# A change to a kernel

A Trainium2 kernel in raw Bass. Each change is traced through the code before it is run; then its result is given, and at the end why.

## The inputs

From the reference program:

~~~python
kernel_name = 'mk_gnn_resnorm_d4_gnn_r8_4827f5'
~~~

The reference program's inputs, by name, type and shape:

~~~text
x: float32 [1250, 768]
src: int32 [20000]
dst: int32 [20000]
edge_type_34: int32 [20000]
edge_weight1: float32 [20000, 1]
L0_gnn_W_ah: float32 [768, 768]
L0_gnn_b_ah: float32 [768]
L0_gnn_W0: float32 [768, 768]
L0_gnn_a_src0: float32 [4, 192]
L0_gnn_a_dst0: float32 [4, 192]
L0_gnn_b0: float32 [768]
L0_gnn_W1: float32 [768, 768]
L0_gnn_a_src1: float32 [4, 192]
L0_gnn_a_dst1: float32 [4, 192]
L0_gnn_b1: float32 [768]
L0_gnn_W2: float32 [768, 768]
L0_gnn_a_src2: float32 [4, 192]
L0_gnn_a_dst2: float32 [4, 192]
L0_gnn_b2: float32 [768]
L0_gnn_W_out: float32 [2304, 768]
L0_gnn_b_out: float32 [768]
L1_gnn_W: float32 [768, 768]
L1_gnn_b: float32 [768]
L2_gnn_W: float32 [64, 64]
L2_gnn_attn_l: float32 [1, 12, 64]
L2_gnn_attn_r: float32 [1, 12, 64]
L2_gnn_W_res: float32 [64, 64]
L3_gnn_W_rel: float32 [34, 768, 768]
L3_gnn_W_root: float32 [768, 768]
L3_gnn_b_rgcn: float32 [768]
L3_gnn_W_gcn: float32 [768, 768]
L3_gnn_b_gcn: float32 [768]
~~~

## The kernel

This version passes the check below. Parts that the changes do not touch are left out, as marked.

~~~python
from contextlib import ExitStack, contextmanager
import concourse.bass as bass
from concourse import mybir
F32 = mybir.dt.float32
F32R = mybir.dt.float32r
BF16 = mybir.dt.bfloat16
I32 = mybir.dt.int32
U16 = mybir.dt.uint16
ALU = mybir.AluOpType
ACT = mybir.ActivationFunctionType
AX = mybir.AxisListType.X
P = 128
N = 1250
NT = (N + P - 1) // P
NP = NT * P
D = 768
KC = D // P
HALF = D // 2
E = 20000
EP, ET = 125, 160
R = 34
RT = (E + R * (P - 1)) // P + 1
# ... lines 23 to 29 left out
EPS_LN = 1e-5
TINY = 1e-16
WORK = 5 * KC * D
WAYS = 8
class Steps:
    def __init__(self, eng, sem, carrier=None):
        self.eng, self.sem, self.base, self.k, self.carrier = eng, sem, 0, 0, carrier
    def __call__(self, ins):
        ins.then_inc(self.sem, 1)
        self.k += 1
        self.eng.wait_ge(self.sem, self.base + self.k)
    def count(self, ins):
        ins.then_inc(self.sem, 1)
        self.k += 1
    def wait(self):
        self.eng.wait_ge(self.sem, self.base + self.k)
    def carry(self):
        self.eng.sem_inc(self.carrier, 1)
    @contextmanager
    def loop(self, times, per):
        start = self.base + self.k
        with self.eng.Fori(0, times) as i:
            self.base, self.k = start + i * per, 0
            yield i
            assert self.k == per, (self.k, per)
        self.base, self.k = start + times * per, 0
def build(nc, a, out):
    ctx = ExitStack()
    with ctx:
        def sb(name, shape, dt=F32):
            return ctx.enter_context(nc.sbuf_tensor(name, shape, dt))
        def sem(name):
            return ctx.enter_context(nc.semaphore(name))
        def dram(name, shape, dt=F32):
            return nc.dram_tensor(name, shape, dt, kind="Internal").ap()
        xa_d = dram("xa_d", (NP, D))
        h_d = [dram(f"feat{l}_d", (NP, D + 4)) for l in range(3)]
        gat_d = [dram(f"gat{l}_d", (NP, D)) for l in range(3)]
# ... lines 68 to 74 stand in the diff
        relrec_d = dram("relrec_d", (P * RT, 2), I32)
        dstrec_d = dram("dstrec_d", (P * BT, REC))
        inv_d = dram("inv_d", (NP * R, 1))
        lrow_d = dram("lrow_d", (24 * NT, P))
        shift_d = dram("shift_d", (12, 3, NP), BF16)
        cnt = sb("cnt", [P, NT * NP], U16)
        ct = sb("ct", [P, NT * CW], U16)
        ident = sb("ident", [P, P])
# ... lines 83 to 89 left out
        end_rel = sb("end_rel", [1, R + 2], I32)
# ... lines 91 to 94 left out
        with nc.sbuf_tensor("mask1", [P, NT * NP], BF16) as mask1, nc.sbuf_tensor("work", [P, WORK], F32) as work, \
             nc.sbuf_tensor("hbuf", [P, NT * (D + 12)], F32) as hbuf:
            pass
        with nc.sbuf_tensor("xsplit7", [P, 8 * D], F32R) as xsplit7:
# ... lines 99 to 102 left out
        wplain = sb("wplain", [P, KC * D])
        hsplit = sb("hsplit", [P, NT * (D + 12)], F32R)
        ps = ctx.enter_context(nc.psum_tensor("ps", [P, 8, 512], F32))
# ... lines 106 to 109 left out
        mask2v = ct[:, :].bitcast(BF16).rearrange("p (j n) -> p j n", j=NT)
        drec3 = drec[:, :].rearrange("p (k c) -> p k c", c=REC)
        class Carve:
            def __init__(self, region, size):
                self.region, self.size, self.at = region, size, 0
            def __call__(self, n, dt=F32, parts=P):
                w = n if dt in (F32, I32) else (n + 1) // 2
                v = self.region[0:parts, self.at:self.at + w]
                self.at += w
                assert self.at <= self.size, self.at
                return v if dt is F32 else v.bitcast(dt)
        def tile_rows(j):
            return N - j * P if isinstance(j, int) and j == NT - 1 else P
        def halves(v):
            return v.rearrange("p (a n) -> p a n", a=2)
        met = sem("met")
        meetings = {}
        def meet(eng):
            meetings[eng] = meetings.get(eng, 0) + 1
            eng.drain().then_inc(met, 1)
            eng.wait_ge(met, 5 * meetings[eng])
        dve_step, act_step, pool_step = sem("dve_step"), sem("act_step"), sem("pool_step")
        dve_carrier, pool_carrier = sem("dve_carrier"), sem("pool_carrier")
        dense_sems = {n: sem("dense_" + n) for n in ("w_in0", "w_in1", "turned", "taken", "product", "emptied")}
# ... lines 134 to 140 stand in the diff
                self.rows, self.w, self.K = rows, weights, len(rows)
                self.w_at, self.rows_at, self.xt_at = w_at, rows_at, xt_at
                self.bias, self.bias_at = bias, bias_at
                self.pick = f"w_in{dense_counts['stages'] % 2}"
                dense_counts["stages"] += 1
                self.w_in, self.rows_in = dense_sems[self.pick], dense_sems["rows_in"]
                self.turned = dense_sems["turned"]
                self.taken = dense_sems["taken"]
                self.product = dense_sems["product"]
# ... lines 150 to 156 stand in the diff
                self.all_products = dense_counts["product"]
            def weight(self, c):
                return self.w_at[c // KC][:, c % KC, :] if isinstance(self.w_at, list) else self.w_at[:, c, :]
            def load(self, sp, parts=None):
                for r in range(self.K) if parts is None else parts:
                    sp.dma_start(self.w_at[r] if isinstance(self.w_at, list) else self.w_at[:, r * KC:(r + 1) * KC, :],
                                 self.w[r].rearrange("(c p) n -> p c n", p=P)).then_inc(self.w_in, 16)
                if self.bias is not None and (parts is None or 1 in parts):
                    sp.dma_start(self.bias_at, self.bias.rearrange("(a n) -> a n", a=1)).then_inc(self.w_in, 16)
            def load_piece(self, sp, c):
                sp.dma_start(self.w_at[:, c, :], self.w[0][c * P:(c + 1) * P, :]).then_inc(self.w_in, 16)
            def stream_tile(self, sp, j, u, rows=None):
                n = rows or tile_rows(j)
                sp.wait_ge(self.turned, self.b["turned"] + self.K * (j + 1))
                for r in range(self.K):
                    sp.dma_start(self.rows_at[0:n, u, r, :], self.rows[r][bass.ds(j * P, n), :]).then_inc(self.rows_in[u], 16)
                if self.beside is not None:
                    sp.wait_ge(self.emptied, self.b["emptied"] + j + 1)
                    sp.dma_start(self.beside[1][0:n, u, :], self.beside[0][bass.ds(j * P, n), :]).then_inc(self.beside[2][u], 16)
# ... lines 176 to 185 left out
            def multiply(self, pe):
                K = self.K
                pe.wait_ge(self.turned, self.b["turned"] + 0)
                pe.wait_ge(self.product, self.b["product"])
                pe.sem_inc(self.turned, 2 * K)
                pe.sem_inc(self.product, 2)
                pe.wait_ge(self.w_in, self.b[self.pick] + 16 * (K * self.pieces + (self.bias is not None)))
                def turn(i, u, r):
                    q = K * u + r
                    if r == 0:
                        pe.wait_ge(self.rows_in[u], self.b["rows_in"] + 16 * K * (i + 1))
                    if K > 1 and q >= 2:
                        pe.wait_ge(self.taken, self.b["taken"] + 2 * K * i + q - 1)
                    for c in range(KC):
                        last = pe.transpose(ps[:, 2 * (q % 2) + c // 3, (c % 3) * P:(c % 3 + 1) * P],
                                            self.rows_at[:, u, r, c * P:(c + 1) * P], ident[:, :])
                    last.then_inc(self.turned, 1)
                def times(i, u):
                    j = 2 * i + u
                    pe.wait_ge(self.taken, self.b["taken"] + K * (j + 1))
                    pe.wait_ge(self.emptied, self.b["emptied"] + j + 1)
# ... lines 207 to 224 left out
                    last.then_inc(self.product, 1)
                if K == 1:
# ... lines 227 to 232 left out
                    for u in range(2):
                        times(NT // 2 - 1, u)
                else:
                    with pe.Fori(0, NT // 2) as i:
                        for u in range(2):
# ... lines 238 to 243 stand in the diff
                pe.sem_inc(self.turned, 2)
                pe.sem_inc(self.product, 2)
                def turn(j):
                    pe.wait_ge(self.rows_in[j % 2], self.b["rows_in"] + 16 * (j // 2 + 1))
                    for c in range(KC):
                        last = pe.transpose(ps[:, c // 3, (c % 3) * P:(c % 3 + 1) * P], self.rows_at[:, j % 2, 0, c * P:(c + 1) * P],
                                            ident[:, :])
                    last.then_inc(self.turned, 1)
                def times(j):
                    pe.wait_ge(self.emptied, self.b["emptied"] + j + 2)
                    for h in range(2):
                        o = ps[:, 2 + h, 0:HALF]
                        for c in range(KC):
                            last = pe.matmul(o, self.xt_at[:, j % 2, c, :], self.weight(c)[:, h * HALF:(h + 1) * HALF],
                                             start=(c == 0), stop=(c == KC - 1 and self.bias is None))
                        if self.bias is not None:
                            last = pe.matmul(o, ones[0:1, :], self.bias_at[:, h * HALF:(h + 1) * HALF], start=False, stop=True)
                    last.then_inc(self.product, 1)
                turn(0)
                pe.wait_ge(self.w_in, self.b[self.pick] + 16 * (1 + (self.bias is not None)))
                for j in range(NT):
                    pe.wait_ge(self.taken, self.b["taken"] + j + 1)
# ... lines 266 to 269 left out
            def take(self, act, i, u, col=None, step=None):
                K, j = self.K, 2 * i + u
                act.wait_ge(self.product, self.b["product"] + j + 1)
                for r in range(K):
                    q = K * u + r
                    act.wait_ge(self.turned, self.b["turned"] + 2 * K + 2 * K * i + q + 1)
                    if col is None:
                        ins = act.activation(self.xt_at[:, u, r * KC:(r + 1) * KC, :].rearrange("p (a b) n -> p a (b n)", a=2),
                                             ps[:, 0:2, 0:HALF] if self.single else ps[:, 2 * (q % 2):2 * (q % 2) + 2, 0:HALF], ACT.Copy)
                    else:
                        for c in range(KC):
                            ins = act.activation(self.xt_at[:, u, r * KC + c, :],
                                                 ps[:, 2 * (q % 2) + c // 3, (c % 3) * P:(c % 3 + 1) * P],
                                                 ACT.Relu, bias=col[:, r * KC + c:r * KC + c + 1])
                    if self.split is not None and col is None:
                        ins = act.activation(halves(self.split[2][:, u, :]), ps[:, 2 * (q % 2):2 * (q % 2) + 2, 0:HALF], ACT.Copy)
                    elif self.split is not None:
                        step(ins)
                        ins = act.activation(self.split[2][:, u, :], self.xt_at[:, u].rearrange("p c n -> p (c n)"), ACT.Copy)
                    ins.then_inc(self.taken, 1)
            def split_weights(self, v, step):
                whi, wlo, _, _, (s_w, _), n = self.split
                w = self.w_at.rearrange("p c n -> p (c n)")
                v.wait_ge(self.w_in, self.b[self.pick] + 16)
# ... lines 294 to 296 left out
            def low_rows(self, v, i, u):
                _, _, xhi, xlo, (_, s_x), n = self.split
                v.wait_ge(self.taken, self.b["taken"] + 2 * i + u + 1)
                v.wait_ge(self.product, self.b["product"] + 2 * i + u + 1)
                v.tensor_tensor(xlo[:, u, :], self.xt_at[:, u].rearrange("p c n -> p (c n)"), xhi[:, u, :].bitcast(F32), ALU.subtract)\
                 .then_inc(s_x, 1)
            def take_and_empty(self, act, loop, per, empty, before=None):
                for u in range(2):
                    self.take(act, 0, u)
                with loop(NT // 2 - 1, per) as i:
                    if before is not None:
                        before(i + 1)
                    for u in range(2):
                        empty(2 * i + u, u, i)
                        self.take(act, i + 1, u)
                for u in range(2):
                    empty(NT - 2 + u, u, NT // 2 - 1)
            def psum(self, u):
                if self.single:
                    return ps[:, 2:4, 0:HALF]
                return ps[:, 4 + 2 * u:6 + 2 * u, 0:HALF]
        norm_var, norm_root = sem("norm_var"), sem("norm_root")
        class Norm:
            used = 0
            def __init__(self):
                self.var, self.root = norm_var, norm_root
                self.b = NT * Norm.used
                Norm.used += 1
            def vector(self, v, step, z, j):
                st = small[:, 0:12].rearrange("p (a n) -> p a n", a=2)
                mv = small[:, 12:14]
                step.count(v.bn_stats(st[:, 0, :], z[:, 0:HALF]))
                step(v.bn_stats(st[:, 1, :], z[:, HALF:D]))
                step.carry()
                step(v.bn_aggr(mv, st))
                v.tensor_scalar(small[:, 14:15], mv[:, 1:2], EPS_LN, None, ALU.add).then_inc(self.var, 1)
                v.wait_ge(self.root, self.b + j + 1)
                step(v.reciprocal(small[:, 16:17], small[:, 15:16]))
                step(v.tensor_scalar(z, z, mv[:, 0:1], small[:, 16:17], ALU.subtract, ALU.mult))
            def scalar(self, act, j):
                act.wait_ge(self.var, self.b + j + 1)
                act.activation(small[:, 15:16], small[:, 14:15], ACT.Sqrt).then_inc(self.root, 1)
            VSTEPS = 5
# ... lines 340 to 459 left out
        def dve_phase1(v, step):
            v.wait_ge(s_edges, 48)
            v.wait_ge(s_const, 2)
            src, dst, typ = (edges[:, k, :] for k in range(3))
# ... lines 464 to 472 left out
            for g, b0, nb, _, _, _ in PREFIX:
                key = rec[:, :, 2] if g == 0 else fbuf[:, 1, :]
# ... lines 475 to 572 left out
        def scatter(g, which):
            before = 0 if which == 1 else 16 * (ET // WAYS)
# ... lines 575 to 667 left out
        def act_phase3(act):
            def row(j, u):
                act.wait_ge(s_cturn, j + 1)
                act.wait_ge(s_rused, j + 1)
                act.activation(crow[:, u, :], ct[:, bass.ds(j * CW, NP)], ACT.Copy).then_inc(s_row, 1)
            def turned(j, u):
# ... lines 674 to 688 left out
            act.activation(dinv[:, :], deg, ACT.Sqrt).then_inc(s_root, 1)
# ... lines 690 to 695 left out
        def act_lr_rows(act, n, lrt):
            act.wait_ge(att_sems[0][0], n)
            act.activation(lrt[0:12 * NT, :], ps[0:12 * NT, 7, 0:2 * P], ACT.Copy).then_inc(att_sems[0][1], 1)
# ... lines 699 to 709 left out
        class Attention:
            H, CUTS = 12, [(0, 418), (418, 834), (834, N)]
            AHEAD = NT
            def __init__(self, C, mask, columns, outs, isolated):
                self.C, self.mask, self.columns, self.outs, self.isolated = C, mask, columns, outs, isolated
                self.narrow = C < P
                self.banks = 2 if self.narrow else 5
# ... lines 717 to 722 stand in the diff
                self.Rb.append(cv(N))
                self.p = [cv(NP) for _ in range(3)]
                self.junk = cv(N)
                self.o = [cv(NT * C) for _ in range(2)]
                if self.narrow:
# ... lines 728 to 741 left out
                H, T = self.H, NT * self.H
# ... lines 743 to 751 left out
            def sp(self, sp):
                H = self.H
# ... lines 754 to 761 left out
                def features(h):
                    if self.narrow:
                        return
                    if h >= 3:
# ... lines 766 to 771 stand in the diff
                                 allow_slow_non_contiguous=True).then_inc(self.s_c_out, 16)
                    sp.wait_ge(self.s_c_out, self.at["c_out"] + 16 * (h + 1))
                    if h >= 2:
                        sp.wait_ge(self.s_add, self.at["add"] + 3 * NT * (h - 1))
# ... lines 776 to 784 left out
                for h in range(H):
                    if h + 3 < H:
                        l_row(h + 3)
                    if h + 1 < H:
# ... lines 789 to 795 stand in the diff
                    beside(h)
                    g.wait_ge(self.s_out, self.at["out"] + h + 1)
                    dram, h0 = self.outs[h]
                    g.dma_start(dram.rearrange("(j p) n -> p j n", p=P)[:, :, h0 * C:(h0 + 1) * C],
                                self.o[h % 2].rearrange("p (j c) -> p j c", j=NT)).then_inc(self.s_stored[h % 2], 16)
                for u in range(2):
                    g.wait_ge(self.s_stored[u], self.at["stored"] + 16 * (self.H // 2))
            def dve(self, v, step):
                H, C = self.H, self.C
# ... lines 805 to 817 left out
                def shifts(h):
# ... lines 819 to 832 left out
                    v.tensor_tensor(b[2], self.d, b[1], ALU.subtract).then_inc(self.s_c, 1)
                def weigh(q):
                    p = self.p[q % 3]
                    v.wait_ge(self.s_exp, self.at["exp"] + 3 * (q + 1))
                    v.scalar_tensor_tensor(p[:, 0:N], p[:, 0:N], 1.0, cnt3[:, q % NT, 0:N], ALU.min, ALU.mult).then_inc(self.s_p, 1)
                def evict(h):
                    if self.narrow:
# ... lines 840 to 846 stand in the diff
                    o = self.o[h % 2].rearrange("p (b t c) -> p b t c", b=self.banks, c=C)
                    step(v.tensor_scalar(den, acc[:, :, :, C], TINY, None, ALU.max if self.narrow else ALU.add))
                    step(v.reciprocal(self.den, self.den))
                    for b in range(self.banks):
                        ins = v.tensor_tensor(o[:, b], acc[:, b, :, 0:C], den[:, b].unsqueeze(2).to_broadcast([P, self.tpb, C]), ALU.mult)
                        ins.then_inc(self.s_free, 1)
                    v.wait_ge(self.s_free, self.at["free"] + self.banks * (h + 1))
                    v.sem_inc(self.s_out, 1)
# ... lines 855 to 862 left out
                late = 3 if self.narrow else 0
                for q in range(NT * H):
                    weigh(q)
# ... lines 866 to 872 stand in the diff
                    if q >= NT * H:
                        return [lambda: None] * 3
                    h, s = divmod(q, NT)
# ... lines 876 to 931 left out
            def act(self, act):
                H = self.H
                def relu(q, b):
# ... lines 935 to 943 left out
                    act.activation(ps[:, b, 0:c1 - c0], self.Rb[h % 2][:, c0:c1], ACT.Relu, bias=lr[:, col:col + 1]).then_inc(self.s_relu, 1)
                def exponent(q, b):
# ... lines 946 to 950 left out
                    act.wait_ge(self.s_add, self.at["add"] + 3 * q + b + 1)
                    act.activation(self.p[q % 3][:, c0:c1], ps[:, b, 0:c1 - c0], ACT.Exp, bias=self.l2[:, col:col + 1], scale=1.0 - SLOPE)\
                       .then_inc(self.s_exp, 1)
                def sums_out(h):
# ... lines 955 to 957 left out
                    for k, n0 in enumerate(range(0, NP, 512)):
                        n1 = min(NP, n0 + 512)
                        act.activation(self.flat[:, n0:n1], ps[0:self.C + 1, 3 + k, 0:n1 - n0], ACT.Copy).then_inc(self.s_flat, 1)
# ... lines 961 to 983 left out
        def store_tiles(g, step, ready, slots, dst, stored, before=0):
            def store(j, u):
                g.wait_ge(ready, before + j + 1)
                step.carry()
                n = tile_rows(j) if dst is out else P
                g.dma_start(dst[bass.ds(j * P, n), :], slots[0:n, u, :]).then_inc(stored[u], 16)
            with g.Fori(0, NT // 2 - 1) as i:
                for u in range(2):
                    store(2 * i + u, u)
            for u in range(2):
                store(NT - 2 + u, u)
            for u in range(2):
                g.wait_ge(stored[u], 8 * before + 16 * (NT // 2))
        def two(name):
            return [sem(f"{name}{u}") for u in range(2)]
# ... lines 999 to 1010 left out
        for l in range(3):
            whi4, wlo4 = (wsplit[:, (2 * (l % 2) + k) * KC * D:(2 * (l % 2) + k + 1) * KC * D] for k in range(2))
            W_OUT.append(Dense(f"wout{l}", [gat_d[l]], [a["L0_gnn_W_out"][l * D:(l + 1) * D, :]],
                               wplain[:, :].rearrange("p (c n) -> p c n", c=KC), rows4, xt4,
                               split=(whi4, wlo4, xhi4, xlo4, (s_split4, s_low4), l), pieces=KC))
# ... lines 1016 to 1047 left out
        def dve_wout(v, step):
            def split(l, c):
# ... lines 1050 to 1090 left out
        class Convolution:
            def __init__(self, turn, rows, weight, bias, x_dram, out_dram):
# ... lines 1093 to 1096 left out
                self.dense = Dense("conv", [rows], [weight], work[:, 3 * KC * D:4 * KC * D].rearrange("p (c n) -> p c n", c=KC),
                                   xp(2 * D).rearrange("p (u r n) -> p u r n", u=2, r=1),
                                   xp(2 * D).rearrange("p (u c n) -> p u c n", u=2, c=KC),
                                   split=(whi, wlo, xhi, xlo, (conv_sems["w_split"], conv_sems["x_low"]), turn))
# ... lines 1101 to 1122 left out
            def act(self, act, step):
                d = self.dense
                def empty(j, u, i):
                    act.wait_ge(d.product, d.b["product"] + j + 3)
                    act.activation(halves(self.g[:, bass.ds(j * D, D)]), d.psum(u), ACT.Copy, scale=dinv[:, bass.ds(j, 1)])\
                       .then_inc(self.s_ghi, 1)
# ... lines 1129 to 1202 left out
            def pool(self, g, step):
                store_tiles(g, step, self.s_ready, self.z, self.out_dram, self.stored, self.at)
# ... lines 1205 to 1221 left out
        def sp_heads(sp):
            for vec, name in zip(avecs5, ("L2_gnn_attn_l", "L2_gnn_attn_r")):
                sp.dma_start(vec, a[name].rearrange("o h c -> (o h c)").partition_broadcast(P)).then_inc(s_vecs, 16)
# ... lines 1225 to 1228 left out
            with sp.Fori(0, NT // 2) as i:
                for u in range(2):
                    j = 2 * i + u
                    sp.wait_ge(s_turn5, j + 1)
                    sp.dma_start(rows5[:, u, :], x2_d[bass.ds(j * P, P), :]).then_inc(s_rows5[u], 16)
# ... lines 1234 to 1260 left out
        def act_heads(act, step):
# ... lines 1262 to 1264 left out
            with step.loop(NT // 2, 4) as i:
# ... lines 1266 to 1271 left out
                for u in range(2):
                    j = 2 * i + u
                    act.wait_ge(s_res5[u], 16 * (i + 1))
                    for hf in range(2):
                        act.wait_ge(s_prod5, 2 * j + hf + 3)
                        for b, n in ((0, 2), (1, 1)):
                            blocks = ps[:, 4 + 2 * hf + b, 0:n * 2 * P].rearrange("p (c k m) -> p c k m", k=2, m=P)
                            head = 6 * hf + 4 * b
                            act.activation(hbuf[:, bass.ds(j * (D + 12) + head * 65, 65 * 2 * n)].rearrange("p (c h m) -> p c h m", h=2, m=65)[:, :, :, 0:64],
                                           blocks[:, :, 0, :].rearrange("p c (h m) -> p c h m", h=2), ACT.Copy)
                            ins = act.activation(res5[:, u, head * 64:head * 64 + n * P].rearrange("p (c m) -> p c m", m=P),
                                                 blocks[:, :, 1, :], ACT.Copy)
                        step(ins)
                        act.sem_inc(s_free5, 1)
# ... lines 1286 to 1364 stand in the diff
                    g.wait_ge(s_turn7, k - GW + 1)
                g.indirect_dma_start(out=rows7[:, k % GW, 0, :], out_offset=None, in_=x3_d,
                                     in_offset=bass.IndirectOffsetOnAxis(relrec[:, 2 * k:2 * k + 1], 0)).then_inc(s_gath[k % GW], 16)
            def low(k):
# ... lines 1369 to 1375 stand in the diff
                if k + GW < RT:
                    gather(k + GW)
                low(k)
# ... lines 1379 to 1386 stand in the diff
                if not isinstance(k, int) or k >= 2:
                    pe.wait_ge(s_take7, k - 1)
                for c in range(KC):
                    last = pe.transpose(ps[:, 2 * (u % 2) + c // 3, (c % 3) * P:(c % 3 + 1) * P], rows7[:, u % GW, 0, c * P:(c + 1) * P], ident[:, :])
                last.then_inc(s_turn7, 1)
            def messages(k, u):
                r = pe.value_load(tile_rel[0:1, bass.ds(k, 1)], min_val=0, max_val=R - 1)
                pe.wait_ge(s_split7, r + 2)
# ... lines 1395 to 1397 left out
                for h in range(2):
                    for q, (x, w) in enumerate(((xhi7, whi7), (xhi7, wlo7), (xlo7, whi7))):
                        for c in range(KC):
                            last = pe.matmul(ps[:, 4 + 2 * (u % 2) + h, 0:HALF], x[:, u, c * P:(c + 1) * P],
                                             w[:, bass.ds(base + (c * D + h * HALF), HALF)],
                                             start=(q == 0 and c == 0), stop=(q == 2 and c == KC - 1))
# ... lines 1404 to 1409 stand in the diff
                    turn(u + 2, i + 1 + (u + 2) // GW, GW * i + u + 2)
                    messages(GW * i + u, u)
            for k in range(whole * GW, RT):
                if k + 2 < RT:
# ... lines 1414 to 1429 stand in the diff
                    act.wait_ge(s_lo7, k - 1)
                if not isinstance(k, int) or k >= XW:
                    act.wait_ge(s_prod7, k - 1)
                step.count(act.activation(xt7[:, u % 2].rearrange("p (a b) n -> p a (b n)", a=2),
                                          ps[:, 2 * (u % 2):2 * (u % 2) + 2, 0:HALF], ACT.Copy))
                step(act.activation(halves(xhi7[:, u % XW, :]), ps[:, 2 * (u % 2):2 * (u % 2) + 2, 0:HALF], ACT.Copy))
                act.sem_inc(s_take7, 1)
            def store(k, u, stores):
                act.wait_ge(s_prod7, k + 3)
# ... lines 1439 to 1442 left out
                act.dma_start(msg_d[bass.ds(k * P, P), :], msg7[:, u % 2, :]).then_inc(s_msgst[u % 2], 16)
# ... lines 1444 to 1462 left out
            for u in range(2):
                act.wait_ge(s_msgst[u], 16 * (RT // 2 + 1))
# ... lines 1465 to 1500 left out
        def dve_sum(v, step):
            v.tensor_copy(rows8, drec3[:, :, 3]).then_inc(s_idx8, 1)
            def select(k, u):
                if not isinstance(k, int) or k >= 2:
                    v.wait_ge(s_sum8, k - 1)
                v.tensor_tensor(sel8[:, GT * u:GT * (u + 1), :], iota[:, 0:P].unsqueeze(1).to_broadcast([P, GT, P]),
                                drec3[:, bass.ds(GT * k, GT), 1].unsqueeze(2).to_broadcast([P, GT, P]), ALU.is_equal).then_inc(s_sel8, 1)
            def add(k, u):
# ... lines 1509 to 1526 left out
        def sp_h1(sp):
            sp.dma_start(h1_d.rearrange("(j p) n -> p j n", p=P), hbuf[:, 0:NT * D].rearrange("p (j n) -> p j n", j=NT)).then_inc(s_h1, 16)
# ... lines 1529 to 1531 left out
        def _(sp):
# ... lines 1533 to 1535 left out
            sp.dma_start(inv_d.rearrange("(j p r) c -> p j (r c)", p=P, r=R), inv).then_inc(s_invd, 16)
# ... lines 1537 to 1542 left out
            sp_wout(sp)
            meet(sp)
            conv1.sp(sp)
            meet(sp)
# ... lines 1547 to 1555 stand in the diff
            meet(sp)
            sp_h1(sp)
            meet(sp)
            conv3.sp(sp)
            meet(sp)
        @block.tensor
        def _(pe):
# ... lines 1563 to 1569 left out
            meet(pe)
            conv1.pe(pe)
            meet(pe)
            pe_heads(pe)
# ... lines 1574 to 1580 stand in the diff
            meet(pe)
            meet(pe)
            conv3.pe(pe)
            meet(pe)
        @block.scalar
        def _(act):
# ... lines 1587 to 1594 left out
            conv1.act(act, step)
            meet(act)
            act_heads(act, step)
# ... lines 1598 to 1604 stand in the diff
            meet(act)
            conv3.act(act, step)
            meet(act)
        @block.vector
        def _(v):
# ... lines 1610 to 1617 left out
            conv1.dve(v, step)
            meet(v)
            self_loops(v, step, ALU.subtract)
# ... lines 1621 to 1631 stand in the diff
            meet(v)
            conv3.dve(v, step)
            meet(v)
        @block.gpsimd
        def _(g):
# ... lines 1637 to 1640 left out
            g.wait_ge(s_invs, 16 * RT)
            meet(g)
            pool_wout(g, step)
            meet(g)
            conv1.pool(g, step)
# ... lines 1646 to 1654 stand in the diff
            meet(g)
            meet(g)
            conv3.pool(g, step)
# ... lines 1658 to 1678 left out
~~~

## The check

Each version is built for the chip and then run in the instruction-level simulator with its race detector on. The run must end, and the outputs must be finite and agree with the reference within bounds. A version can fail by a data race, a semaphore race, a deadlock, NaN or inf, wrong values, a read of memory that it has not written, or a refusal by the build. The simulator fills memory that was never written with NaN and refuses most reads of bytes that still belong to an earlier tile.

## Change 1, to the kernel above

~~~diff
--- before.py
+++ after.py
@@ -68,7 +68,6 @@
         x1_d = dram("x1_d", (NP, D))
         x2_d = dram("x2_d", (NP, D))
         res_d = dram("res_d", (NP, D))
-        agg2_d = dram("agg2_d", (NP, D))
         x3_d = dram("x3_d", (NP, D))
         h1_d = dram("h1_d", (NP, D))
         msg_d = dram("msg_d", (RT * P, D))
@@ -134,7 +133,7 @@
         dense_sems["rows_in"] = [sem(f"dense_rows_in{u}") for u in range(2)]
         dense_counts = {n: 0 for n in [*dense_sems, "stages"]}
         class Dense:
-            def __init__(self, name, rows, weights, w_at, rows_at, xt_at, bias=None, bias_at=None, beside=None, split=None, single=False, pieces=1):
+            def __init__(self, name, rows, weights, w_at, rows_at, xt_at, bias=None, bias_at=None, beside=None, split=None, single=False, pieces=1, resident=False):
                 self.split = split
                 self.single, self.pieces = single, pieces
                 self.beside = beside
@@ -150,7 +149,7 @@
                 self.emptied = dense_sems["emptied"]
                 K, nw = self.K, 16 * (self.K * pieces + (bias is not None))
                 self.b = dict(dense_counts)
-                for key, more in ((self.pick, nw), ("rows_in", 16 * K * (NT // 2)), ("turned", K * (NT + 2)), ("taken", K * NT),
+                for key, more in ((self.pick, nw), ("rows_in", 0 if resident else 16 * K * (NT // 2)), ("turned", K * (NT + 2)), ("taken", K * NT),
                                   ("product", NT + 2), ("emptied", NT + 2)):
                     dense_counts[key] += more
                 self.all_turned = dense_counts["turned"]
@@ -238,6 +237,32 @@
                             for r in range(K):
                                 turn(i, u, r)
                             times(i, u)
+            def multiply_resident(self, pe, rows, ready):
+                pe.wait_ge(self.turned, self.b["turned"] + 0)
+                pe.wait_ge(self.product, self.b["product"])
+                pe.sem_inc(self.turned, 2)
+                pe.sem_inc(self.product, 2)
+                pe.wait_ge(self.w_in, self.b[self.pick] + 16)
+                def turn(j):
+                    pe.wait_ge(ready, j + 1)
+                    if j >= 2:
+                        pe.wait_ge(self.taken, self.b["taken"] + j - 1)
+                    for c in range(KC):
+                        last = pe.transpose(ps[:, 2 * (j % 2) + c // 3, (c % 3) * P:(c % 3 + 1) * P], rows(j)[:, c * P:(c + 1) * P], ident[:, :])
+                    last.then_inc(self.turned, 1)
+                def times(j):
+                    pe.wait_ge(self.taken, self.b["taken"] + j + 1)
+                    pe.wait_ge(self.emptied, self.b["emptied"] + j + 1)
+                    for h in range(2):
+                        for c in range(KC):
+                            last = pe.matmul(ps[:, 4 + 2 * (j % 2) + h, 0:HALF], self.xt_at[:, j % 2, c, :],
+                                             self.weight(c)[:, h * HALF:(h + 1) * HALF], start=(c == 0), stop=(c == KC - 1))
+                    last.then_inc(self.product, 1)
+                turn(0)
+                for j in range(NT):
+                    if j + 1 < NT:
+                        turn(j + 1)
+                    times(j)
             def multiply_single(self, pe, between):
                 pe.wait_ge(self.turned, self.b["turned"] + 0)
                 pe.wait_ge(self.product, self.b["product"])
@@ -717,6 +742,8 @@
                 self.b0 = 6 if self.narrow else 3
                 self.tpb = NT // self.banks
                 cv = Carve(work, WORK)
+                if self.narrow:
+                    cv(NT * D)
                 self.Lb = [cv(N) for _ in range(2)]
                 self.Rb = [cv(N)]
                 self.lrt = cv(2 * P)
@@ -766,6 +793,13 @@
                         sp.wait_ge(self.s_agg, self.at["agg"] + NT * (h - 2))
                     sp.dma_start(self.slots[h % 3], h_d[h // 4].rearrange("(j p) n -> p j n", p=P)[:, :, (h % 4) * 193:(h % 4 + 1) * 193])\
                       .then_inc(self.s_feat[h % 3], 16)
+                def parts(h):
+                    if not self.narrow:
+                        return
+                    if h:
+                        sp.wait_ge(s_cols6, h)
+                    for k, dram in enumerate((res_d, x2_d)):
+                        sp.dma_start(parts6[:, k], dram.rearrange("(j p) n -> p j n", p=P)[:, :, h * 64:(h + 1) * 64]).then_inc(s_parts6, 16)
                 def shift(h):
                     sp.wait_ge(self.s_c, self.at["c"] + h + 1)
                     sp.dma_start(shift_d[h].rearrange("t (j p) -> p t j", p=P), self.parts[h % 2].rearrange("p (t j) -> p t j", t=3),
@@ -789,7 +823,20 @@
                         r_row(h + 1)
                     if h + 2 < H:
                         features(h + 2)
+                    parts(h)
+                    if h + 2 < H:
                         shift(h + 2)
+            def pool_rows(self, g, step):
+                for h in range(self.H - 1):
+                    g.wait_ge(self.s_out, self.at["out"] + h + 1)
+                    self.columns_of_rows(g, step, h)
+            def columns_of_rows(self, eng, step, h):
+                o = self.o[h % 2].rearrange("p (j c) -> p j c", j=NT)
+                eng.wait_ge(s_parts6, 32 * (h + 1))
+                step(eng.tensor_tensor(o, o, parts6[:, 0], ALU.add))
+                step(eng.tensor_scalar(o, o, 0.0, None, ALU.max))
+                step(eng.tensor_tensor(z6[:, :, h * 64:(h + 1) * 64], o, parts6[:, 1], ALU.add))
+                eng.sem_inc(s_cols6, 1)
             def pool(self, g, beside=lambda h: None):
                 C = self.C
                 for h in range(self.H):
@@ -840,7 +887,9 @@
                         v.wait_ge(self.s_back, h + 1)
                     else:
                         v.wait_ge(self.s_agg, self.at["agg"] + NT * (h + 1))
-                    if h >= 2:
+                    if h >= 2 and self.narrow:
+                        v.wait_ge(s_cols6, h - 1)
+                    elif h >= 2:
                         v.wait_ge(self.s_stored[h % 2], self.at["stored"] + 16 * (h // 2))
                     acc = ps[:, self.b0:self.b0 + self.banks, 0:self.tpb * (C + 1)].rearrange("p b (t c) -> p b t c", c=C + 1)
                     den = self.den.rearrange("p (b t) -> p b t", b=self.banks)
@@ -866,7 +915,13 @@
                     maximum(q + NT + self.AHEAD)
                     if q >= NT and q % NT == late:
                         evict(q // NT - 1)
+                    if self.narrow and q >= 2 * NT and q % (2 * NT) == late + 4:
+                        stats6(v, step, q // NT - 1)
                 evict(H - 1)
+                if self.narrow:
+                    v.wait_ge(s_cols6, H - 1)
+                    self.columns_of_rows(v, step, H - 1)
+                    stats6(v, step, H - 1)
             def pe(self, pe):
                 H, C = self.H, self.C
                 def add(q):
@@ -1286,79 +1341,107 @@
                     act.dma_start(res_d[bass.ds(j * P, P), :], res5[:, u, :]).then_inc(s_res5[u], 16)
             for u in range(2):
                 act.wait_ge(s_res5[u], 16 * (NT // 2 + 1))
-        att2 = Attention(D // 12, mask2v, [(h * NT, (12 + h) * NT) for h in range(12)], [(agg2_d, h) for h in range(12)], True)
+        z6 = work[:, 0:NT * D].rearrange("p (j n) -> p j n", j=NT)
+        m6 = Carve(mask1[:, :].bitcast(F32), NT * NP // 2)
+        parts6 = m6(2 * NT * 64).rearrange("p (k j c) -> p k j c", k=2, j=NT)
+        w6 = m6(KC * D).rearrange("p (c n) -> p c n", c=KC)
+        st6 = m6(NT * 36).rearrange("p (j n) -> p j n", j=NT)
+        mv6 = m6(NT * 2).rearrange("p (j n) -> p j n", j=NT)
+        root6 = m6(NT)
+        s_parts6, s_cols6 = sem("x3_parts_in"), sem("x3_columns_added")
+        norm6 = Norm()
+        def stats6(v, step, h):
+            if h % 2 == 0:
+                return
+            v.wait_ge(s_cols6, h + 1)
+            for j in range(NT):
+                step.count(v.bn_stats(st6[:, j, 3 * (h - 1):3 * (h + 1)], z6[:, j, 64 * (h - 1):64 * (h + 1)]))
+        att2 = Attention(D // 12, mask2v, [(h * NT, (12 + h) * NT) for h in range(12)], None, True)
         def self_loops(v, step, op):
             for j in range(NT):
                 blk = cnt3[:, j, j * P:(j + 1) * P]
                 step.count(v.tensor_tensor(blk, blk, ident[:, :], op))
             step.wait()
-        c6 = Carve(work, WORK)
-        in6 = [c6(2 * D).rearrange("p (u n) -> p u n", u=2) for _ in range(3)]
-        s_in6, s_st6 = two("x3_parts_in"), two("x3_stored")
-        s_ready6 = sem("x3_ready")
-        norm6 = Norm()
-        def sp_join(sp):
-            W_ROOT.load(sp)
-            def parts(j, u, i):
-                if not isinstance(i, int) or i:
-                    sp.wait_ge(s_st6[u], 16 * i)
-                for t, src in zip(in6, (agg2_d, res_d, x2_d)):
-                    sp.dma_start(t[:, u, :], src[bass.ds(j * P, P), :]).then_inc(s_in6[u], 16)
+        s_st6 = two("x3_stored")
+        s_ready6, s_bias6 = sem("x3_ready"), sem("root_bias_in")
+        brow6 = work[:, 3 * KC * D:3 * KC * D + D]
+        def dve_root(v, step):
+            step.wait()
+            step.carry()
+            for j in range(NT):
+                step.count(v.bn_aggr(mv6[:, j, :], st6[:, j, :]))
+            step.wait()
+            step(v.tensor_scalar(root6, mv6[:, :, 1], EPS_LN, None, ALU.add))
+            v.sem_inc(norm6.var, NT)
+            v.wait_ge(norm6.root, norm6.b + NT)
+            step(v.reciprocal(root6, root6))
+            for j in range(NT):
+                z = z6[:, j, :]
+                v.tensor_scalar(z, z, mv6[:, j, 0:1], root6[:, j:j + 1], ALU.subtract, ALU.mult).then_inc(s_ready6, 1)
+            v.wait_ge(s_bias6, 16)
+            for j in range(NT):
+                v.wait_ge(W_ROOT.product, W_ROOT.b["product"] + j + 3)
+                v.tensor_tensor(halves(hbuf[:, j * D:(j + 1) * D]), W_ROOT.psum(j % 2), halves(brow6), ALU.add).then_inc(W_ROOT.emptied, 1)
+                c = j - 4
+                if c == 0:
+                    v.wait_ge(s_wrel, 16)
+                    for u in range(2):
+                        v.wait_ge(s_st6[u], 16 * (NT // 2))
+                if c >= 0:
+                    split7(v, step, 0, c)
+        def act_root(act):
+            act.wait_ge(norm6.var, norm6.b + NT)
+            act.activation(root6, root6, ACT.Sqrt).then_inc(norm6.root, 1)
+            act.sem_inc(norm6.root, NT - 1)
+            for j in range(NT):
+                W_ROOT.take(act, j // 2, j % 2)
+        def pool_root(g, step):
+            for j in range(NT):
+                g.wait_ge(s_ready6, j + 1)
+                step.carry()
+                g.dma_start(x3_d[j * P:(j + 1) * P, :], z6[:, j, :]).then_inc(s_st6[j % 2], 16)
             for u in range(2):
-                parts(u, u, 0)
-            with sp.Fori(0, NT // 2 - 1) as i:
-                for u in range(2):
-                    parts(2 * (i + 1) + u, u, i + 1)
-                    W_ROOT.stream_tile(sp, 2 * i + u, u, P)
-            for u in range(2):
-                sp.wait_ge(s_st6[u], 16 * (NT // 2))
-                W_ROOT.stream_tile(sp, NT - 2 + u, u, P)
-        def dve_join(v, step):
-            with step.loop(NT // 2, 2 * (2 + Norm.VSTEPS)) as i:
-                for u in range(2):
-                    z = in6[0][:, u, :]
-                    v.wait_ge(s_in6[u], 48 * (i + 1))
-                    step(v.tensor_tensor(z, z, in6[1][:, u, :], ALU.add))
-                    step(v.scalar_tensor_tensor(z, z, 0.0, in6[2][:, u, :], ALU.max, ALU.add))
-                    norm6.vector(v, step, z, 2 * i + u)
-                    v.sem_inc(s_ready6, 1)
+                g.wait_ge(s_st6[u], 16 * (NT // 2))
         whi7, wlo7 = wsplit[:, 0:2 * KC * D], wsplit[:, 2 * KC * D:4 * KC * D]
         GW = XW = 4
         c7 = Carve(ct[:, :].bitcast(F32), NT * CW // 2)
         rows7 = c7(GW * D).rearrange("p (u r n) -> p u r n", u=GW, r=1)
         xt7 = c7(2 * D).rearrange("p (u c n) -> p u c n", u=2, c=KC)
         msg7 = c7(2 * D).rearrange("p (u n) -> p u n", u=2)
-        brow7 = msg7[0:1, 0, :]
         xhi7, xlo7 = (xsplit7[:, k * XW * D:(k + 1) * XW * D].rearrange("p (u n) -> p u n", u=XW) for k in range(2))
-        W_ROOT = Dense("root", [x3_d], [a["L3_gnn_W_root"]], wplain[:, :].rearrange("p (c n) -> p c n", c=KC),
-                       rows7, xt7, a["L3_gnn_b_rgcn"], brow7)
+        W_ROOT = Dense("root", [x3_d], [a["L3_gnn_W_root"]], w6, None, xt7, resident=True)
         conv3 = Convolution(1, h1_d, a["L3_gnn_W_gcn"], a["L3_gnn_b_gcn"], x3_d, out)
         s_wrel, s_msgst = sem("wrel_in"), two("messages_stored")
         s_gath = [sem(f"rows_gathered{u}") for u in range(GW)]
         s_turn7, s_take7, s_prod7, s_emp7, s_lo7 = (sem(n) for n in ("turned7", "taken7", "product7", "emptied7", "low_parts7"))
         s_split7 = sem("weights_split7")
-        s_rootout = sem("root_out")
         def sp_rel(sp):
-            sp.wait_ge(W_ROOT.product, W_ROOT.all_products)
-            with sp.Fori(0, R) as r:
-                sp.wait_ge(s_split7, r + 1)
-                sp.dma_start(wplain[:, :].rearrange("p (c n) -> p c n", c=KC),
-                             a["L3_gnn_W_rel"].rearrange("r (c p) n -> r p c n", p=P)[bass.ds(r, 1)].rearrange("r p c n -> (r p) c n"))\
-                  .then_inc(s_wrel, 16)
+            rel = a["L3_gnn_W_rel"].rearrange("r (c p) n -> r p c n", p=P)
+            w = wplain[:, :].rearrange("p (c n) -> p c n", c=KC)
+            sp.wait_ge(s_ready6, 1)
+            sp.dma_start(brow6, a["L3_gnn_b_rgcn"].partition_broadcast(P)).then_inc(s_bias6, 16)
+            sp.dma_start(w, rel[0]).then_inc(s_wrel, 16)
+            with sp.Fori(0, R - 1) as i:
+                sp.wait_ge(s_split7, i + 2)
+                sp.dma_start(w, rel[bass.ds(i + 1, 1)].rearrange("r p c n -> (r p) c n")).then_inc(s_wrel, 16)
+        def split7(v, step, u, c):
+            at = u * KC * D + c * D
+            w = wplain[:, c * D:(c + 1) * D]
+            step(v.tensor_copy(whi7[:, at:at + D], w))
+            step(v.tensor_tensor(wlo7[:, at:at + D], w, whi7[:, at:at + D].bitcast(F32), ALU.subtract))
+            if c == KC - 1:
+                v.sem_inc(s_split7, 1)
         def dve_rel(v, step):
-            v.sem_inc(s_split7, 1)
-            with step.loop(R // 2, 2 * KC) as i:
-                for u in range(2):
-                    r = 2 * i + u
-                    last = v.value_load(end_rel[0:1, bass.ds(r, 1)], min_val=0, max_val=RT)
-                    v.wait_ge(s_wrel, 16 * (r + 1))
-                    v.wait_ge(s_prod7, last + 2)
-                    for c in range(KC):
-                        at = u * KC * D + c * D
-                        w = wplain[:, c * D:(c + 1) * D]
-                        step(v.tensor_copy(whi7[:, at:at + D], w))
-                        ins = v.tensor_tensor(wlo7[:, at:at + D], w, whi7[:, at:at + D].bitcast(F32), ALU.subtract)
-                    ins.then_inc(s_split7, 1)
+            def relation(r, u):
+                last = v.value_load(end_rel[0:1, bass.ds(r, 1)], min_val=0, max_val=RT)
+                v.wait_ge(s_wrel, 16 * (r + 1))
+                v.wait_ge(s_prod7, last + 2)
+                for c in range(KC):
+                    split7(v, step, u, c)
+            with step.loop(R // 2 - 1, 4 * KC) as i:
+                for u in range(2):
+                    relation(2 * i + 1 + u, 1 - u)
+            relation(R - 1, 1)
         def pool_rel(g, step):
             def gather(k):
                 if k >= GW:
@@ -1369,7 +1452,6 @@
                 g.wait_ge(s_take7, k + 1)
                 g.tensor_tensor(xlo7[:, k % XW, :], xt7[:, k % 2].rearrange("p c n -> p (c n)"), xhi7[:, k % XW, :].bitcast(F32),
                                 ALU.subtract).then_inc(s_lo7, 1)
-            g.wait_ge(W_ROOT.turned, W_ROOT.all_turned)
             for k in range(GW):
                 gather(k)
             for k in range(RT):
@@ -1379,8 +1461,7 @@
             for u in range(GW):
                 g.wait_ge(s_gath[u], 16 * len(range(u, RT, GW)))
         def pe_rel(pe):
-            W_ROOT.multiply(pe)
-            pe.wait_ge(s_rootout, 1)
+            W_ROOT.multiply_resident(pe, lambda j: z6[:, j, :], s_ready6)
             pe.sem_inc(s_prod7, 2)
             def turn(u, gathers, k):
                 pe.wait_ge(s_gath[u % GW], 16 * gathers)
@@ -1404,6 +1485,7 @@
                 last.then_inc(s_prod7, 1)
             for k in range(2):
                 turn(k, 1, k)
+            pe.wait_ge(W_ROOT.emptied, W_ROOT.b["emptied"] + NT + 2)
             whole = (RT - 2) // GW
             with pe.Fori(0, whole) as i:
                 for u in range(GW):
@@ -1414,16 +1496,8 @@
                     turn(k + 2, (k + 2) // GW + 1, k + 2)
                 messages(k, k % GW)
         def act_rel(act, step):
-            def norms(i):
-                for u in range(2):
-                    norm6.scalar(act, 2 * i + u)
-            def empty(j, u, i):
-                act.wait_ge(W_ROOT.product, W_ROOT.b["product"] + j + 3)
-                step(act.activation(halves(hbuf[:, bass.ds(j * D, D)]), W_ROOT.psum(u), ACT.Copy))
-                act.sem_inc(W_ROOT.emptied, 1)
-            norms(0)
-            W_ROOT.take_and_empty(act, step.loop, 2, empty, before=norms)
-            act.sem_inc(s_rootout, 1)
+            act_root(act)
+            act.wait_ge(W_ROOT.product, W_ROOT.all_products)
             def take(k, u):
                 act.wait_ge(s_turn7, k + 1)
                 if not isinstance(k, int) or k >= 2:
@@ -1547,9 +1621,8 @@
             sp_heads(sp)
             meet(sp)
             sp_lr_rows(sp, 2, att2.lrt)
+            W_ROOT.load(sp)
             att2.sp(sp)
-            meet(sp)
-            sp_join(sp)
             sp_rel(sp)
             meet(sp)
             conv3.dense.load(sp)
@@ -1574,7 +1647,6 @@
             meet(pe)
             pe_lr_rows(pe, 2)
             att2.pe(pe)
-            meet(pe)
             pe_rel(pe)
             meet(pe)
             pe_sum(pe)
@@ -1598,7 +1670,6 @@
             meet(act)
             act_lr_rows(act, 2, att2.lrt)
             att2.act(act)
-            meet(act)
             act_rel(act, step)
             meet(act)
             meet(act)
@@ -1621,11 +1692,11 @@
             dve_heads(v, step)
             meet(v)
             att2.dve(v, step)
-            meet(v)
+            v.sem_inc(W_ROOT.emptied, 2)
+            v.sem_inc(s_split7, 1)
+            dve_root(v, step)
+            dve_rel(v, step)
             self_loops(v, step, ALU.add)
-            v.sem_inc(W_ROOT.emptied, 2)
-            dve_join(v, step)
-            dve_rel(v, step)
             meet(v)
             dve_sum(v, step)
             meet(v)
@@ -1646,9 +1717,8 @@
             meet(g)
             pool_heads(g, step)
             meet(g)
-            att2.pool(g)
-            meet(g)
-            store_tiles(g, step, s_ready6, in6[0], x3_d, s_st6)
+            att2.pool_rows(g, step)
+            pool_root(g, step)
             pool_rel(g, step)
             meet(g)
             pool_sum(g, step)
~~~

### Trace

1. Hunks in order.
   - `agg2_d` goes. `Dense` gains `resident` (`rows_in` grows by 0), and `multiply_resident` uses banks 0-3 for turns and 4-7 for products.
   - Narrow `Attention` carves `NT*D` words first. SP gains `parts(h)` before `shift(h+2)`.
   - `pool_rows`/`columns_of_rows` replace the `agg2_d` store. `evict` waits on `s_cols6`, and `stats6` is interleaved.
   - `z6` is work[0:7680]. parts6, w6, st6, mv6 and root6 lie in mask1. `dve_root`, `act_root` and `pool_root` are new.
   - The bias moves to `brow6`. `dve_rel`/`sp_rel` are shifted by one relation, and `s_rootout` and the `turned` wait go.
   - One `meet` is removed per engine, and `self_loops(ADD)` moves later.

2. Meets: exactly one is removed in each of SP, PE, Act, DVE and Pool, so `5 * meetings` stays balanced.

3. Space in mask1: NT*NP//2 = 6400 words. 1280 + 4608 = 5888, +360 = 6248, +20 = 6268, +10 = 6278. It fits. The work carve starts at 7680; the printed narrow items add 2500+1250+256+1250+3840+1250+1280 = 11626, giving 19306 of 23040. The rest of the carve is left out, so the total cannot be formed.

4. Can `parts(h)` before `shift(h+2)` close a cycle? It waits `s_cols6 >= h`, so head h-1 must be evicted, at DVE q = 10h+3. `shift(h+2)` already waits for s_add of 3*NT*(h+1), all adds of head h. The p buffers number three and `weigh(q)` waits on exp, so the last add of head h is expected only after weigh near 10h+5, past that evict; the guards of add and exp are partly left out. The shift was therefore already later than the new wait. Pool's head h-1 needs only `s_parts6 >= 32h`, issued one SP trip earlier. No new cycle shows.

5. Trips of parts. h=0: no wait, 32 arrives, and Pool runs head 0 after s_out 1. h=1: waits cols6 1. h=11: waits 11, given by Pool's heads 0..10; DVE then waits 384 = 32*12. Both DMAs of a head share a semaphore, but the next pair is issued only after `s_cols6`, and each wait is the full count. parts6 is reread only after its readers finished, because `step` waits before `sem_inc`.

6. `o` reuse: evict(h) with h >= 2 waits cols6 >= h-1, meaning head h-2 (same slot) is consumed. For h=2 that is 1, which is right. Head 11 in slot 1 follows head 9, cols6 >= 10. The final DVE wait at 11 covers head 10.

7. stats6: q=27 gives h=1, q=47 gives 3, up to q=107 giving 9, and 11 after the loop. At q=27 it waits cols6 >= 2; evict(1) ran at q=23. parts(1) is behind shift(2), which waits for head 2's s_c, given by DVE at q=9, and for the adds of head 0. st6 columns are 0:6, 6:12, ..., 30:36, each over 128 columns, so equal counts. `bn_aggr` gets a flat [P,36] where the old code passed [P,2,6]; the Trainium skill does not say whether the flat form is read alike. Six consecutive records of six words are the same bytes order, so the residual is only the builder's shape check.

8. `dve_root` statistics: `step.wait()` closes the bn_stats, then bn_aggr, wait, root6 = var+eps, var += 10. Act waits b+10, takes the square root, and root gets 1 from the ACTIVATE plus 9 from `sem_inc`. The 9 may land early, but DVE waits for 10, which needs the ACTIVATE's completion. The reciprocal and the in-place normalise follow with `step` between dependents, as a same-engine read-after-write needs (page "VectorE: DVE Perf Modes" of the Trainium skill).

9. Root pipeline.
   - turned, product and emptied start with +2. turn(j) waits taken b+j-1, so tile j-2 has left banks 2*(j%2).
   - times(j) waits emptied b+j+1, so tile j-2 is emptied. Act's take waits product b+j+1 for xt7 slot j-2 and turned b+2+j+1.
   - DVE waits product b+j+3. Totals: turned 12, taken 10, product 12, emptied 12, matching the counts declared. w_in is 16 for one load.
   - These waits keep different engines out of one bank at the same time (PE pair against the DVE pair), as the page "PSUM — Partial Sum Buffer" demands. The DVE add has one PSUM input and writes fp32 SBUF.

10. Does split7 of relation 0 overwrite live z6? If wsplit shares work's start (lines 99-102 are left out; 4*KC*D + KC*D = WORK suggests wsplit then wplain), whi7 u=0 covers tiles 0-5 and chunk c covers tile c. At c=0, j=4, product covers tiles 0..4, hence turn(5) too. Chunk 5 runs at j=9. Both `s_st6[u]` reached 80 first, so the x3 stores have read z6. Relation 1 in slot 1 covers tiles 6-9, after every product. wlo7 u=0 is 9216..13823, and brow6 at 13824 is wlo7 slot 1, written only after DVE's last bias add. This closes.

11. SP's DMAs to brow6 and wplain wait `s_ready6 >= 1`. By then DVE is past all weigh, evict and cols6, Act is past att2 through norm root, and SP's own shift DMAs were waited. The att2 buffers are dead.

12. xsplit7 appears to alias mask1: xhi7 0..3071 and xlo7 3072..6143 overlie w6 (1280..5887). Act's first xhi7 write follows `act.wait_ge(W_ROOT.product, W_ROOT.all_products)`, and Pool's xlo7 follows s_take7. st6 was already aggregated; mv6 and root6 begin at 6248, outside. xt7 is protected by the same product wait.

13. Gathers into rows7 (ct) follow `s_st6` at 80 for both slots, so x3_d has landed and mask2v is dead. The dropped `turned` wait guarded rows7 as the root's input, which is now z6.

14. PSUM into relations: turns 0 and 1 use banks 0-3, whose last readers are covered by times(9)'s taken wait of b+10. Messages write 4-7 after emptied NT+2. This replaces `s_rootout`.

15. Relation counting: s_split7 is 1, then 2 after relation 0. SP loads i+1 after i+2. DVE's relation r waits 16*(r+1). The loop has 16 trips covering 1..32 with slots 1,0, then 33 in slot 1, matching parity. Steps per trip are 2*12 = 24 = 4*KC. prod7 starts +2 before relation 1 needs it.

16. `self_loops(ADD)` runs after dve_rel and before the meet; the printed relation phase reads no cnt, and conv3 comes after. hbuf is written only after att2's last evict, when its features are no longer read.

17. Weighing: no fault was met. The riskiest access is split7 over z6, closed by the product wait at j=4 with the `s_st6` waits. Residual risks are the unseen carve total, the unseen alias lines and the flat bn_aggr operand. The forecast is that this version will pass.

Verdict before the run: it passes the check (chance of passing: 82 in 100).

### Result

The version passed the check. It also gave the right result on a Trainium2 chip.

## Why change 1 passed

A near version failed with a semaphore race:

~~~text
SemaphoreRace: DVE (I-17473) waits for semaphore $217 x3_stored0 >= 16, which can be met by Pool (I-20347) (incremented it to 16) and also by Pool (I-20371) (incremented it to 80): on hardware the wait may pass after either.
~~~

From that version to this one:

~~~diff
--- before.py
+++ after.py
@@ -1386,6 +1386,7 @@
                 if c == 0:
                     v.wait_ge(s_wrel, 16)
+                    for u in range(2):
+                        v.wait_ge(s_st6[u], 16 * (NT // 2))
                 if c >= 0:
-                    v.wait_ge(s_st6[c % 2], 16 * (c // 2 + 1))
                     split7(v, step, 0, c)
         def act_root(act):
~~~

The riskiest place is DVE's first `split7` write into bytes that Pool's x3 stores still read. `whi7` chunk `c` covers tile `c` of `z6` if `wsplit` starts where `work` does, which the left-out lines do not show.

`pool_root` issues five stores on each `s_st6[j % 2]`. Between them it waits only for `s_ready6`, never for an earlier store, so several can be in flight on one semaphore. DVE now waits for `16 * (NT // 2)` = 80 on both semaphores before chunk 0. That is every increment, so no subset of the stores can meet it.

The near version waited `16 * (c // 2 + 1)`, which is 16 for `c` = 0. The message says `x3_stored0 >= 16` could be met by I-20347, which took the semaphore to 16, and also by I-20371, which took it to 80. These are likely the first and the fifth store on that semaphore.

The rule comes from the message. The Trainium skill's DMA page gives the mechanism: engines finish independently, so a later DMA's increments can fill an earlier one's count. The near version on a chip: not run.

PE's reads of `z6` are closed separately. `W_ROOT.b["product"] + j + 3` at `j` = 4 covers `turn(5)`, issued before `times(4)`.

The trace in hindsight. The forecast was right. Step 10 decided it: it names the overlap of `whi7` with `z6` and the wait for 80 on both slots, and step 13 uses the same total for the gathers. Neither says why a partial count would fail with five unspaced stores per semaphore.

Steps 3, 10 and 12 rested on left-out carve or alias lines. Step 4 rested on partly unseen guards, step 16 on unseen readers. The result settles that the build accepts the space and the flat `bn_aggr` operand of step 7, that its values agree, and that the earlier `parts(h)` wait does not deadlock. The alias map itself stays unprinted.

To carry over. When a change reuses a buffer that several DMAs on one semaphore still read, check whether the increments that the wait does not count are ordered after the wait or after the increments that it counts. If they are ordered after neither, a wait on that semaphore shows that any one is done only if it is for a total that includes them.
